# Transformer layer with latent attention and a top-2 mixture of experts

A Trainium2 kernel in raw Bass, and a series of changes to it. Each change is traced through the code, then its result is given.

Each engine runs its own program over 32 row tiles through `sections`, and raw semaphores carry every order between engines and between dependent vector steps. Matmuls mostly work on high and low half-precision parts of each operand and accumulate in the PSUM tensors `s_ps`, `t_ps` and `o_ps`, which scalar and vector empty. After attention, `ln2` writes rows to `xs2`, and pool scatters each row to two expert lists in DRAM. The expert phase then walks `NMT` = 80 list tiles: sync loads them into 8 `xg` slots, the tensor, scalar and vector engines run the expert, scalar puts the result in one of 4 `m_ys` slots, and pool scatters it to `y_exp` while counting `m_out[q]`. A last loop adds the dense rows and the two expert outputs.

## The inputs

The reference program's inputs, by name, type and shape:

~~~text
L0_attn_hidden_states: float32 [4, 1024, 256]
L0_attn_Wqa: float32 [256, 192]
L0_attn_Wqb: float32 [192, 2048]
L0_attn_Wkva: float32 [256, 128]
L0_attn_Wkvb: float32 [64, 3072]
L0_attn_Wo: float32 [2048, 256]
L0_ffn_gate_w: float32 [16, 256]
L0_ffn_w_gate_up: float32 [16, 256, 352]
L0_ffn_w_down: float32 [16, 176, 256]
L0_ffn_shared_gate_up: float32 [256, 704]
L0_ffn_shared_down: float32 [352, 256]
~~~

## The kernel

This version passes the check below. Parts that the changes do not touch are left out, as marked.

~~~python
from contextlib import ExitStack
import numpy as np
import concourse.bass as bass
from concourse import mybir
ALU = mybir.AluOpType
ACT = mybir.ActivationFunctionType
AX_X = mybir.AxisListType.X
F32, F16, BF16 = mybir.dt.float32, mybir.dt.float16, mybir.dt.bfloat16
I32, U32 = mybir.dt.int32, mybir.dt.uint32
ds = bass.ds
P = 128
B, S, D = 4, 1024, 256
H, QL, NOPE, ROPE, VD = 16, 192, 64, 64, 128
C = 64
HD = NOPE + ROPE
TB = S // P
NT = B * TB
KD = D // P
NQ = H * HD
E, I_E, TOPK = 16, 176, 2
SI = 2 * I_E
KE = 88
EPS = 1e-5
LIST = NT * P + P
DUMMY = E * LIST
NMT = (NT * P * TOPK) // P + E
ROW = 2 * D + 2
NY = TOPK * NT * P
WMAX = 64.0
HSCALE = 2.0 ** -15
GROUP = [8, 4, 2, 2, 1, 1, 1, 1]
UNITS = [H // g for g in GROUP]
UB = sum(UNITS)
UPRE = [sum(UNITS[:i]) for i in range(TB)]
LN_STEPS = 15
NEWTON = 3
SEED = 1597463007.0
A_Q, A_KV, A_O, A_SG, A_SD, A_R, A_GU, A_D = range(8)
class Tile:
    def __init__(self, off, b=None):
        self.off, self.b = off, b
        self.i = off % TB
    def at(self, k):
        return Tile(self.off + k, self.b)
    def count(self, per, k):
        return per * self.off + k if self.b is None else self.b * (per * TB) + (per * self.off + k)
    def pair(self, per):
        n = per * (self.off // 2 + 1)
        return n if self.b is None else self.b * (per * TB // 2) + n
    def units(self, per, u, k):
        n = per * (UB * (self.off // TB) + UPRE[self.i]) + k
        n = n + per * u
        return n if self.b is None else self.b * (per * UB) + n
    def row(self):
        return P * self.off if self.b is None else self.b * (P * TB) + P * self.off
    def exists(self):
        return self.b is not None or 0 <= self.off < NT
class Steps:
    def __init__(self, eng, sem, per, first):
        self.eng, self.sem, self.per, self.first, self.n = eng, sem, per, first, 0
    def do(self, ins, after_wait=None):
        self.n += 1
        assert self.n <= self.per
        ins.then_inc(self.sem, 1)
        self.eng.wait_ge(self.sem, self.first(self.per, self.n))
        if after_wait is not None:
            after_wait(self.eng)
PEEL = 4
def sections(eng, emit):
    for off in range(PEEL):
        emit(Tile(off))
    with eng.Fori(0, B - 1) as b:
        for off in range(PEEL, PEEL + TB):
            emit(Tile(off, b))
    for off in range((B - 1) * TB + PEEL, NT + 2):
        emit(Tile(off))
def build(nc, x, wqaT, wqb_peT, wqb_nopeT, wkva, wkT, wvT, wo, gateT, wgu, wd, wsg, wsd,
# ... lines 78 to 80 left out
    with ctx:
        def sb(name, shape, dt):
            return ctx.enter_context(nc.sbuf_tensor(name, shape, dt))
        def sem(name):
            return ctx.enter_context(nc.semaphore(name))
        lists = nc.dram_tensor("lists", [DUMMY + P, ROW], F16, kind="Internal").ap()
        y_exp = nc.dram_tensor("y_exp", [NY, D], F32, kind="Internal").ap()
        dense = nc.dram_tensor("dense", [NT * P, D], F32, kind="Internal").ap()
# ... lines 89 to 122 left out
        NPE = (H + 1) * ROPE
# ... lines 124 to 163 left out
        s_ps = ctx.enter_context(nc.psum_tensor("s_ps", [P, 4, 512], F32))
        t_ps = ctx.enter_context(nc.psum_tensor("t_ps", [P, 2, 512], F32))
        o_ps = ctx.enter_context(nc.psum_tensor("o_ps", [P, 2, 512], F32))
# ... lines 167 to 194 left out
        def cut(view, at, *shape):
            n = int(np.prod(shape))
            v = view[:, at:at + n]
            return (v.rearrange("p (a b) -> p a b", a=shape[0]) if len(shape) == 2 else v), at + n
# ... lines 199 to 210 left out
        QLB = QL - P
        SPLITS = [
# ... lines 213 to 219 left out
        N_EARLY = 8
# ... lines 221 to 224 left out
        GC = 4
        gu_w = work[:, 0:GC * 2 * I_E].rearrange("p (e j) -> p e j", e=GC)
        d_w = work[:, GC * 2 * I_E:GC * (2 * I_E + D)].rearrange("p (e j) -> p e j", e=GC)
        XB, YB = 8, 4
        def carve(view, at, shape, dt):
            words = int(np.prod(shape)) * (2 if dt == F16 else 4) // 4
            v = view[:, at:at + words]
            v = v if dt == F32 else v.bitcast(dt)
            names_ = "abcd"[:len(shape)]
            sizes = dict(zip(names_, shape))
            return v.rearrange(f"p ({' '.join(names_)}) -> p {' '.join(names_)}", **sizes), at + words
# ... lines 236 to 246 left out
        CT = 2
# ... lines 248 to 262 left out
        t_exp = sb("t_exp", [1, NMT], F32)
        tab = sb("tab", [1, 2, NMT], I32)
        free_i = sb("free_i", [1, E], I32)
        pad, _ = carve(hT[:, :, :, :].rearrange("p a k n -> p (a k n)").bitcast(F32), 0, (ROW,), F16)
        w_s = sb("w_s", [P, NT], F32)
        w_k = sb("w_k", [P, NT, TOPK], F32)
        w_t = sb("w_t", [P, NT], F32)
        def own_wait(eng):
            eng.sem_inc(s.passed, 1)
        block = ctx.enter_context(nc.Block())
        @block.sync
        def _(sp):
            def load(dst, src, done):
                sp.dma_start(dst, src).then_inc(done, 16)
            load(r_nopeT[0:NOPE], wqb_nopeT, s.w_a)
            load(r_wkT[0:NOPE], wkT, s.w_a)
# ... lines 279 to 295 left out
            def store_dense(t):
                sp.wait_ge(s.dense_done, t.count(1, 1))
                own_wait(sp)
                sp.dma_start(dense[ds(t.row(), P), :], den[:, t.off % 2, :]).then_inc(stored[t.off % 2], 16)
            def section(t):
                p, n3 = t.at(-1), t.at(3)
                if p.exists() and n3.exists():
                    sp.wait_ge(s.x1_done, p.count(1, 1))
                    own_wait(sp)
                if n3.exists():
                    sp.dma_start(x_sb[:, n3.off % 4, :], x[ds(n3.row(), P), :]).then_inc(xin[n3.off % 4], 16)
                if t.at(-2).exists():
                    store_dense(t.at(-2))
            sp.wait_ge(s.lo_made, len(SPLITS))
            for k in range(KD):
                load(gu_raw[:, k], wgu_v[:, k], s.w_gu)
            for k in range(2):
                load(d_raw[0:KE, k], wd_v[:, k], s.w_d)
            sections(sp, section)
            sp.wait_ge(s.used_ready, 1)
            sp.dma_start(lists[DUMMY:DUMMY + P, :], pad[:, :]).then_inc(s.pads, 16)
            for e in range(E):
                row = sp.value_load(free_i[0:1, e:e + 1], min_val=0, max_val=DUMMY - P)
                sp.dma_start(lists[ds(row, P), :], pad[:, :]).then_inc(s.pads, 16)
            sp.wait_ge(s.pads, 16 * (E + 1))
            for par in range(2):
                sp.wait_ge(scattered[par], 16 * TOPK * NT // 2)
            sp.wait_ge(s.tab_ready, 1)
            def expert_rows(n, q):
                row = sp.value_load(tab[0:1, 0, ds(n, 1)], min_val=0, max_val=DUMMY)
                sp.dma_start(xg[:, q, :], lists[ds(row, P), :]).then_inc(xg_in[q], 16)
            for q in range(XB):
                expert_rows(q, q)
            with sp.Fori(1, NMT // XB) as m:
                for q in range(XB):
                    sp.wait_ge(m_out[q], m * 16)
                    own_wait(sp)
                    expert_rows(m * XB + q, q)
            for q in range(XB):
                sp.wait_ge(m_out[q], 16 * (NMT // XB))
            for par in range(2):
                sp.wait_ge(stored[par], 16 * NT // 2)
            def rows(a, first):
                return a[ds(first, CT * P), :].rearrange("(c p) n -> p c n", p=P)
            NC = NT // CT
            with sp.Fori(0, NC // 2) as m:
                for q in range(2):
                    first = m * (2 * CT * P) + q * CT * P
                    sp.wait_ge(s.c_sum, m * 2 + q + 1)
                    own_wait(sp)
                    sp.dma_start(c_in[:, q, 0], rows(dense, first)).then_inc(c_loaded[q], 16)
                    sp.dma_start(c_in[:, q, 1], rows(y_exp, first)).then_inc(c_loaded[q], 16)
                    sp.dma_start(c_in[:, q, 2], rows(y_exp, first + NT * P)).then_inc(c_loaded[q], 16)
        def rank_pairs(i):
            return [(g, j) for g in range(GROUP[i]) for j in range(i + 1)]
        def s_off(i, g):
            return g * (P if i == 0 else 2 * P if i == 1 else 512)
        def att_loop(eng, t, unit):
            n = UNITS[t.i]
# ... lines 355 to 358 left out
            elif rounds > 1:
                with eng.Fori(0, rounds) as k:
                    unit(k * 2, 0, True)
                    unit(k * 2 + 1, 1, True)
# ... lines 363 to 365 left out
        def _(pe_):
            def mm(o, a, b, start, stop):
                return pe_.matmul(o, a, b, start=start, stop=stop)
            pe_.wait_ge(s.w_a, 16 * N_EARLY)
            for h in range(H):
                mm(o_ps[:, h // 8, (h % 8) * C:(h % 8 + 1) * C], r_nopeT[0:NOPE, h, 0:P], r_wkT[0:NOPE, h, :], True, True)
                last = mm(t_ps[0:QLB, h // 8, (h % 8) * C:(h % 8 + 1) * C], r_nopeT[0:NOPE, h, P:QL],
                          r_wkT[0:NOPE, h, :], True, True)
            last.then_inc(s.qb_made, 1)
            pe_.wait_ge(s.qb_copied, 1)
            for m in range(KD):
                for c in range(NQ // 512):
                    src = r_qb if c < 2 else r_pe
                    cc = slice((c % 2) * 512, (c % 2) * 512 + 512)
                    if m:
# ... lines 381 to 384 left out
            for hp in range(H // 2):
                bank = (o_ps if hp % 4 < 2 else t_ps)[:, hp % 2, 0:D]
                if hp >= 4:
                    pe_.wait_ge(s.wo_copied, hp - 3)
# ... lines 389 to 401 left out
            def split_product(o, lhs, rhs, done):
                n = len(done)
                first = True
                for k in done:
                    for a, b in ((0, 0), (0, 1), (1, 0)):
                        last = mm(o, lhs(a, k), rhs(b, k), first, k == done[-1] and a == 1)
                        first = False
                return last
# ... lines 410 to 442 left out
            def scores(t, u, par):
                i, G = t.i, GROUP[t.i]
                L = (i + 1) * P
# ... lines 446 to 456 left out
            def attention(t):
                n, p = t.at(1), t.at(-1)
                i, G = t.i, GROUP[t.i]
                L = (i + 1) * P
# ... lines 461 to 467 left out
                if p.exists():
                    pe_.wait_ge(s.x1_done, p.count(1, 1))
                if t.at(-2).exists():
                    pe_.wait_ge(s.slot_done, t.at(-2).count(1, 1))
# ... lines 472 to 525 left out
                def rows(k):
                    return min(P, SI - k * P)
# ... lines 528 to 551 left out
            pe_.wait_ge(s.tab_ready, 1)
            def xg_transposes(n, q, par, m):
                pe_.wait_ge(xg_in[q], m * 16 + 16)
                for a in range(2):
                    for k in range(KD):
                        last = pe_.transpose(tt[par][:, (2 * a + k) * P:(2 * a + k + 1) * P],
                                             xg[:, q, a * D + k * P:a * D + (k + 1) * P], id16[:, :])
                last.then_inc(s.m_xT, 1)
            def expert_up(n, par):
                e = pe_.value_load(tab[0:1, 1, ds(n, 1)], min_val=0, max_val=E - 1)
                pe_.wait_ge(s.m_xTs, n + 1)
                for g in range(2):
                    last = split_product(s_ps[:, 2 * par + g, 0:I_E], lambda a, k: xgT[:, par, a, k, :],
                                         lambda b, k: wgu_sb[:, k, ds(e, 1), b, g * I_E:(g + 1) * I_E], list(range(KD)))
                last.then_inc(s.m_gu, 1)
            def h_transposes(n, par):
                pe_.wait_ge(s.m_hi, n + 1)
                pe_.wait_ge(s.m_lo, n + 1)
                for a in range(2):
                    for k in range(2):
                        last = pe_.transpose(ot[0][0:KE, (2 * a + k) * P:(2 * a + k + 1) * P],
                                             m_hs[:, par, a, k * KE:(k + 1) * KE], id16[:, :])
                last.then_inc(s.m_hT, 1)
            def expert_down(n):
                e = pe_.value_load(tab[0:1, 1, ds(n, 1)], min_val=0, max_val=E - 1)
                pe_.wait_ge(s.m_hTs, n + 1)
                pe_.wait_ge(s.m_y, n + 1)
                split_product(o_ps[:, 1, 0:D], lambda a, k: m_hT_sb[:, a, k, :],
                              lambda b, k: wd_sb[0:KE, k, ds(e, 1), b, :], list(range(2))).then_inc(s.m_down, 1)
            xg_transposes(0, 0, 0, 0)
            xg_transposes(1, 1, 1, 0)
            expert_up(0, 0)
            xg_transposes(2, 2, 0, 0)
            expert_up(1, 1)
            xg_transposes(3, 3, 1, 0)
            with pe_.Fori(0, NMT // XB - 1) as m:
                for q in range(XB):
                    n = m * XB + q
                    h_transposes(n, q % 2)
                    expert_up(n + 2, q % 2)
                    xg_transposes(n + 4, (q + 4) % XB, q % 2, m + (q + 4) // XB)
                    expert_down(n)
            for n in range(NMT - XB, NMT):
                h_transposes(n, n % 2)
                if n + 2 < NMT:
                    expert_up(n + 2, n % 2)
                if n + 4 < NMT:
                    xg_transposes(n + 4, (n + 4) % XB, n % 2, (n + 4) // XB)
                expert_down(n)
        @block.scalar
        def _(act):
            def copy(o, i):
                return act.copy(o, i)
            act.wait_ge(s.qb_made, 1)
            copy(r_qb[:, 0, :], o_flat)
            copy(r_qb[0:QLB, 1, :], t_ps[0:QLB, :, :].rearrange("p a n -> p (a n)")).then_inc(s.qb_copied, 1)
            for m in range(KD):
                for c in range(NQ // 512):
                    act.wait_ge(s.wq_made, m * 4 + c + 1)
                    copy(r_wq[:, m, c * 512:(c + 1) * 512], s_ps[:, c, :]).then_inc(s.wq_copied, 1)
            for hp in range(H // 2):
                act.wait_ge(s.wo_made, hp + 1)
                copy(r_out[:, hp, :], (o_ps if hp % 4 < 2 else t_ps)[:, hp % 2, 0:D]).then_inc(s.wo_copied, 1)
            act.wait_ge(s.scales, 1)
            for raw, hi, lo, rows, col in SPLITS:
                act.activation(hi[0:rows], raw[0:rows], ACT.Copy, scale=winv[0:rows, col:col + 1]).then_inc(s.hi_made, 1)
            def x_copy(n):
                act.wait_ge(s.xT_made, n.count(1, 1))
                copy(xT[:, :, :, :].rearrange("p a k n -> p (a k n)"), tt[0][:, 0:4 * P]).then_inc(s.xT_ready, 1)
            def q_copies(n):
                act.wait_ge(s.q_made, n.count(5, 1))
                copy(pe[:, H, :], t_ps[:, 1, C:2 * C])
                copy(ks[:, 0, 0:C], t_ps[:, 1, 0:C]).then_inc(s.hi_q, 1)
                for g in range(2):
                    act.wait_ge(s.q_made, n.count(5, 2 + g))
                    last = copy(pe[:, 8 * g:8 * g + 8, :], s_ps[:, 2 + g, :].rearrange("p (h r) -> p h r", r=ROPE))
                last.then_inc(s.pe_ready, 1)
                for g in range(2):
                    act.wait_ge(s.q_made, n.count(5, 4 + g))
                    copy(qs[:, 0, 8 * g:8 * g + 8, 0:NOPE],
                         s_ps[:, g, :].rearrange("p (h r) -> p h r", r=NOPE)).then_inc(s.hi_q, 1)
            def rope_hi(n):
                act.wait_ge(s.rope_done, n.count(1, 1))
                copy(ks[:, 0, C:HD], rot[:, H, :])
                copy(qs[:, 0, :, NOPE:HD], rot[:, 0:H, :]).then_inc(s.hi_rope, 1)
            def qT_copies(n):
                par = n.off % 2
                act.wait_ge(s.qT_made, n.count(5, 1))
                copy(qT[:, par, 0, 0:1024], tt[0]).then_inc(s.qT_act, 1)
                act.wait_ge(s.qT_made, n.count(5, 3))
                copy(qT[:, par, 1, 0:1024], st[2]).then_inc(s.qT_act, 1)
                act.wait_ge(s.qT_made, n.count(5, 5))
                copy(kT[:, :, n.i * P:(n.i + 1) * P], tt[0][:, 0:2 * P].rearrange("p (a n) -> p a n", a=2)).then_inc(s.qT_act, 1)
            def out_hi(p):
                act.wait_ge(s.o_ready, p.count(1, 1))
                copy(os_[:, 0, :], o_sb[:, :]).then_inc(s.hi_o, 1)
            def oT_copy(p):
                act.wait_ge(s.oT_made, p.count(2, 1))
                copy(oT[:, 0, :, :].rearrange("p k n -> p (k n)"), ot[0]).then_inc(s.oT_act, 1)
            def attention(t):
                i, G = t.i, GROUP[t.i]
                L = (i + 1) * P
                n_p = len(rank_pairs(i))
                flat = s_ps[:, :, :].rearrange("p a n -> p (a n)")
                def exps(u, par):
                    act.wait_ge(s.max_ready, t.units(1, u, 1))
                    for g in range(G):
                        base = 1024 * par + s_off(i, g)
                        last = act.activation(probs[:, g * L:(g + 1) * L], flat[:, base:base + L], ACT.Exp,
                                              bias=nmax[:, par, g:g + 1], scale=f_att,
                                              accum_out=ssum[:, t.off % 2, ds(u * G + g, 1)])
                    last.then_inc(s.exp_done, 1)
                def unit(u, par, more):
                    for g in range(2):
                        w = P * min(4, n_p - 4 * g)
                        act.wait_ge(s.p_made, t.units(2, u, g + 1))
                        copy(pT[:, 0, g, 0:w], t_ps[:, g, 0:w]).then_inc(s.hi_p, 1)
                    if more or par == 0:
                        exps(u + 1, 1 - par)
                exps(0, 0)
                att_loop(act, t, unit)
            def shared_act(p):
                act.wait_ge(s.x2T_made, p.count(1, 1))
                copy(x2T[:, :, :, :].rearrange("p a k n -> p (a k n)"), tt[0][:, 0:4 * P]).then_inc(s.x2T_ready, 1)
                act.wait_ge(s.gu_made, p.count(1, 1))
                act.activation(gate[:, :], s_ps[:, 0, 0:SI], ACT.Tanh, scale=f_sgh).then_inc(s.gate_done, 1)
                act.wait_ge(s.hid_done, p.count(1, 1))
                copy(hs[:, 0, :], hid[:, :]).then_inc(s.hi_h, 1)
            def hT_copy(q):
                act.wait_ge(s.hT_made, q.count(1, 1))
                w = SI - 2 * P
                src = tt[0][:, 0:6 * P].rearrange("p (a k n) -> p a k n", a=2, k=3)
                copy(hT[:, :, 0:2, :], src[:, :, 0:2, :]).then_inc(s.hT_ready, 1)
                copy(hT[0:w, :, 2, :], src[0:w, :, 2, :]).then_inc(s.hT_ready, 1)
            act.wait_ge(s.lo_made, len(SPLITS))
            x_copy(Tile(0))
# ... lines 688 to 702 left out
                if t.exists():
                    attention(t)
                if n.exists():
                    rope_hi(n)
                    qT_copies(n)
                if t.at(-1).exists():
                    shared_act(t.at(-1))
            sections(act, section)
            act.wait_ge(s.gu_scale, 1)
            for k in range(KD):
                with act.Fori(0, E // GC) as m:
                    act.wait_ge(s.gu_hi, m + (1 + k * (E // GC)))
                    act.activation(gu_w, gu_raw[:, k, ds(m * GC, GC), :], ACT.Copy, scale=winv[:, A_GU:A_GU + 1])
                    act.activation(d_w[0:KE], d_raw[0:KE, k, ds(m * GC, GC), :], ACT.Copy,
                                   scale=winv[0:KE, A_D:A_D + 1]).then_inc(s.gu_prep, 1)
            act.wait_ge(s.c_w, 1)
            act.activation(w_e[:, :, :].rearrange("p t e -> p (t e)"), w_d[:, :, :].rearrange("p t e -> p (t e)"),
                           ACT.Exp).then_inc(s.w_exp, 1)
            act.activation(w_t[:, :], w_t[:, :], ACT.Exp).then_inc(s.w_exp, 1)
            def xg_copy(n, par):
                act.wait_ge(s.m_xT, n + 1)
                copy(xgT[:, par, :, :, :].rearrange("p a k n -> p (a k n)"), tt[par][:, 0:4 * P]).then_inc(s.m_xTs, 1)
            def expert_gate(n, par):
                act.wait_ge(s.m_gu, n + 1)
                act.activation(m_g[:, :], s_ps[:, 2 * par, 0:I_E], ACT.Tanh, scale=f_guh).then_inc(s.m_gate, 1)
                act.wait_ge(s.m_hid, n + 1)
                copy(m_hs[:, par, 0, :], m_h[:, par, :]).then_inc(s.m_hi, 1)
            def y_copy(n, q, m):
                act.wait_ge(s.m_down, n + 1)
                if not (isinstance(m, int) and n < YB):
                    act.wait_ge(m_out[(q + YB) % XB], m * 16 + (0 if q < YB else 16))
                act.activation(m_ys[:, q % YB, :], o_ps[:, 1, 0:D], ACT.Copy, scale=f_ed).then_inc(s.m_y, 1)
            xg_copy(0, 0)
            xg_copy(1, 1)
            expert_gate(0, 0)
            xg_copy(2, 0)
            expert_gate(1, 1)
            xg_copy(3, 1)
            def expert_round(m, q, n):
                last = isinstance(n, int)
                if not last or n + 2 < NMT:
                    expert_gate(n + 2, q % 2)
                if not last or n + 4 < NMT:
                    xg_copy(n + 4, q % 2)
                y_copy(n, q, m)
            for q in range(XB):
                expert_round(0, q, q)
            with act.Fori(1, NMT // XB - 1) as m:
                for q in range(XB):
                    expert_round(m, q, m * XB + q)
            for q in range(XB):
                expert_round(NMT // XB - 1, q, NMT - XB + q)
            NC = NT // CT
            with act.Fori(0, NC // 2) as m:
                for q in range(2):
                    act.wait_ge(s.c_sum, m * 2 + q + 3)
                    first = m * (2 * CT * P) + q * CT * P
                    act.dma_start(out[ds(first, CT * P), :].rearrange("(c p) n -> p c n", p=P),
                                  c_o[:, q]).then_inc(c_out[q], 16)
            for q in range(2):
                act.wait_ge(c_out[q], 16 * (NC // 2 + 1))
        @block.vector
        def _(dve):
            def link(ins):
                link.n += 1
                ins.then_inc(s.prep, 1)
                dve.wait_ge(s.prep, link.n)
            link.n = 0
            def at(per, k):
                return k
            dve.wait_ge(s.c_in, 16 * 9)
            dve.tensor_copy(id16[:, :], id32[:, :])
            dve.tensor_copy(idbf[:, :], id32[:, :])
            dve.tensor_copy(maskbf[:, :], mask32[:, :])
            dve.tensor_copy(tri16[:, :], probs[:, 0:P])
            dve.memset(ones16[:, :], 1.0)
            dve.memset(ones_e[:, :], 1.0)
            dve.memset(amax[:, :], 0.0)
            link(dve.memset(amax_gu[:, :], 0.0))
            dve.tensor_scalar(used[:, :], iota_e_sb[:, :], float(LIST), None, ALU.mult)
            dve.memset(lg_all[:, :, :], 0.0).then_inc(s.c_ready, 1)
            for q in range(2):
                dve.sem_inc(c_out[q], 16)
            dve.sem_inc(s.m_y, 1)
            dve.sem_inc(s.c_sum, 2)
            dve.sem_inc(s.gu_hi, 1)
            dve.wait_ge(s.w_b, 16 * 5)
            dve.wait_ge(s.wq_copied, 8)
            dve.wait_ge(s.wo_copied, 8)
            for raw, rows, col in ((r_wq[:, :, 0:NQ], P, A_Q), (r_wq[:, :, NQ:], P, A_KV), (r_out, P, A_O),
                                   (r_wsg, P, A_SG), (r_wr, P, A_R)):
                link(dve.tensor_reduce(amax[0:rows, col:col + 1], raw.rearrange("p k n -> p (k n)") if col != A_Q and col != A_KV else raw,
                                       mybir.AxisListType.XY if col in (A_Q, A_KV) else AX_X, ALU.max, apply_absolute_value=True))
            link(dve.memset(r_wsd[SI - 2 * P:P, 2, :], 0.0))
            link(dve.tensor_reduce(amax[:, A_SD:A_SD + 1], r_wsd.rearrange("p k n -> p (k n)"), AX_X, ALU.max,
                                   apply_absolute_value=True))
            dve.sem_inc(s.amax_ready, 1)
            def scales(cols):
                link(dve.tensor_scalar(amax_all[:, cols], amax_all[:, cols], 1e-30, None, ALU.max))
                link(dve.tensor_scalar(wamp[:, cols], amax_all[:, cols], 1.0 / WMAX, None, ALU.mult))
                link(dve.reciprocal(winv[:, cols], wamp[:, cols]))
# ... lines 804 to 810 left out
            link(dve.tensor_scalar(f_sd, f_sd, wamp[:, A_SD:A_SD + 1], None, ALU.mult))
            dve.sem_inc(s.scales, 1)
            for k, (raw, hi, lo, rows, col) in enumerate(SPLITS):
                dve.wait_ge(s.hi_made, k + 1)
                dve.scalar_tensor_tensor(lo[0:rows], raw[0:rows], winv[0:rows, col:col + 1], hi[0:rows],
                                         ALU.mult, ALU.subtract).then_inc(s.lo_made, 1)
            def layernorm(t, src, k, steps_sem, done, write):
                st_ = Steps(dve, steps_sem, LN_STEPS, t.count)
                w = ln_w[:, k, :]
                st_.do(dve.bn_stats(ln_st[:, k, 0:6], src), own_wait)
                st_.do(dve.bn_aggr(ln_mv[:, k, :], ln_st[:, k, 0:6]))
                var, y, u = w[:, 0:1], w[:, 1:2], w[:, 2:3]
                st_.do(dve.tensor_scalar(var, ln_mv[:, k, 1:2], EPS, None, ALU.add))
                st_.do(dve.tensor_scalar(ln_i[:, k, :], var.bitcast(I32), 1, None, ALU.arith_shift_right))
                st_.do(dve.tensor_scalar(y.bitcast(I32), ln_i[:, k, :], -1.0, SEED, ALU.mult, ALU.add))
                for _ in range(NEWTON):
                    st_.do(dve.scalar_tensor_tensor(u, y, var, y, ALU.mult, ALU.mult))
                    st_.do(dve.tensor_scalar(u, u, -0.5, 1.5, ALU.mult, ALU.add))
                    st_.do(dve.tensor_tensor(y, y, u, ALU.mult))
                st_.do(dve.tensor_scalar(xn[:, k, :], src, ln_mv[:, k, 0:1], y, ALU.subtract, ALU.mult))
                assert st_.n == LN_STEPS
                write(xn[:, k, :])
            def ln1(t):
                par = t.off % 2
                if t.at(-2).exists():
                    dve.wait_ge(s.xT_made, t.at(-2).count(1, 1))
                dve.wait_ge(xin[t.off % 4], 16 * (t.off // 4 + 1) if t.b is None else t.b * 32 + 16 * (t.off // 4 + 1))
                def write(v):
                    dve.tensor_copy(xs[:, par, 0, :], v).then_inc(s.ln1_done, 1)
                    dve.wait_ge(s.ln1_done, t.count(2, 1))
                    dve.tensor_tensor(xs[:, par, 1, :], v, xs[:, par, 0, :], ALU.subtract).then_inc(s.ln1_done, 1)
                layernorm(t, x_sb[:, t.off % 4, :], 0, s.ln1s, s.ln1_done, write)
            def q_lo(n):
                dve.wait_ge(s.hi_q, n.count(3, 1))
                dve.tensor_tensor(ks[:, 1, 0:C], t_ps[:, 1, 0:C], ks[:, 0, 0:C], ALU.subtract).then_inc(s.lo_q, 1)
                for g in range(2):
                    dve.wait_ge(s.hi_q, n.count(3, 2 + g))
                    hs_ = slice(8 * g, 8 * g + 8)
                    dve.tensor_tensor(qs[:, 1, hs_, 0:NOPE], s_ps[:, g, :].rearrange("p (h r) -> p h r", r=NOPE),
                                      qs[:, 0, hs_, 0:NOPE], ALU.subtract).then_inc(s.lo_q, 1)
            def qT_copies(n):
                par = n.off % 2
                if n.at(-1).exists():
                    dve.wait_ge(s.o_made, n.at(-1).count(1, 1))
                dve.wait_ge(s.lo_q, n.count(3, 3))
                dve.tensor_copy(ckv[:, :, n.i, :], ks[:, :, 0:C]).then_inc(s.ckv_ready, 1)
                dve.wait_ge(s.qT_made, n.count(5, 2))
                dve.tensor_copy(qT[:, par, 0, 1024:2048], tt[1]).then_inc(s.qT_dve, 1)
                dve.wait_ge(s.qT_made, n.count(5, 4))
                dve.tensor_copy(qT[:, par, 1, 1024:2048], st[3]).then_inc(s.qT_dve, 1)
            def out_norm(p):
                dve.wait_ge(s.o_made, p.count(1, 1))
                if p.at(-1).exists():
                    dve.wait_ge(s.lo_o, p.at(-1).count(1, 1))
                dve.reciprocal(rsum[:, :], ssum[:, p.off % 2, :]).then_inc(s.o_evs, 1)
                dve.wait_ge(s.o_evs, p.count(1, 1))
                dve.tensor_tensor(o_sb[:, :].rearrange("p (h c) -> p h c", c=C), o_flat.rearrange("p (h c) -> p h c", c=C),
                                  rsum[:, :].unsqueeze(2).broadcast_to([P, H, C]), ALU.mult).then_inc(s.o_ready, 1)
            def oT_copy(p):
                dve.wait_ge(s.oT_made, p.count(2, 2))
                dve.tensor_copy(oT[:, 1, :, :].rearrange("p k n -> p (k n)"), ot[1]).then_inc(s.oT_dve, 1)
            def residual(p):
                dve.wait_ge(s.proj_made, p.count(1, 1))
                dve.scalar_tensor_tensor(x1[:, p.off % 2, :], t_ps[:, 0, 0:D], f_out, x_sb[:, p.off % 4, :],
                                         ALU.mult, ALU.add).then_inc(s.x1_done, 1)
            def attention(t):
                i, G = t.i, GROUP[t.i]
                L = (i + 1) * P
                n_p = len(rank_pairs(i))
                flat = s_ps[:, :, :].rearrange("p a n -> p (a n)")
                def maxima(u, par):
                    dve.wait_ge(s.s_made, t.units(1, u, 1))
                    w = s_off(i, 1) if G > 1 else L
                    view = flat[:, 1024 * par:1024 * par + G * w].rearrange("p (g n) -> p g n", g=G)[:, :, 0:L]
                    dve.tensor_reduce(smax[:, par, 0:G], view, AX_X, ALU.max).then_inc(s.maxs, 1)
                    dve.wait_ge(s.maxs, t.units(1, u, 1))
                    dve.tensor_scalar(nmax[:, par, 0:G], smax[:, par, 0:G], f_natt, None, ALU.mult).then_inc(s.max_ready, 1)
                def unit(u, par, more):
                    for g in range(2):
                        w = P * min(4, n_p - 4 * g)
                        dve.wait_ge(s.hi_p, t.units(2, u, g + 1))
                        dve.tensor_tensor(pT[:, 1, g, 0:w], t_ps[:, g, 0:w], pT[:, 0, g, 0:w],
                                          ALU.subtract).then_inc(s.lo_p, 1)
                    if more:
                        maxima(u + 2, par)
                maxima(0, 0)
                maxima(1, 1)
                att_loop(dve, t, unit)
            def ln2(p):
                par = p.off % 2
                if p.at(-2).exists():
                    dve.wait_ge(scattered[par], p.at(-2).pair(32))
                def write(v):
                    k = p.count
                    row = xs2[:, par]
                    dve.tensor_copy(row[:, 0, 0:D], v).then_inc(s.ln2_done, 1)
                    dve.wait_ge(s.ln2_done, k(3, 1))
                    dve.tensor_tensor(row[:, 0, D:2 * D], v, row[:, 0, 0:D], ALU.subtract).then_inc(s.ln2_done, 1)
                    dve.wait_ge(s.ln2_done, k(3, 2))
                    dve.tensor_copy(row[:, 1, 0:2 * D], row[:, 0, 0:2 * D])
                    dve.tensor_copy(row[:, :, 2 * D:ROW].bitcast(I32).rearrange("p k o -> p (k o)"), dest_f[:, :]).then_inc(s.ln2_done, 1)
                    dve.wait_ge(s.ln2_done, k(3, 3))
                    dve.tensor_scalar(dest_f[:, :], dest_f[:, :], float(P), None, ALU.add)
                dve.wait_ge(s.x1_done, p.count(1, 1))
                layernorm(p, x1[:, par, :], 1, s.ln2s, s.ln2_done, write)
            def hidden(p):
                dve.wait_ge(s.gate_done, p.count(1, 1))
                dve.scalar_tensor_tensor(hid[:, :], gate[:, :], 1.0, s_ps[:, 0, 0:SI], ALU.add, ALU.mult).then_inc(s.hids, 1)
                dve.wait_ge(s.hids, p.count(1, 1))
                dve.scalar_tensor_tensor(hid[:, :], hid[:, :], HSCALE, s_ps[:, 1, 0:SI], ALU.mult, ALU.mult).then_inc(s.hid_done, 1)
                dve.wait_ge(s.hi_h, p.count(1, 1))
                dve.tensor_tensor(hs[:, 1, :], hid[:, :], hs[:, 0, :], ALU.subtract).then_inc(s.lo_h, 1)
            def tile_at(ap, p):
                return ap[:, ds(p.off if p.b is None else p.b * TB + p.off, 1), :].rearrange("p a n -> p (a n)")
            def router(p):
                par = p.off % 2
                st_ = Steps(dve, s.route_s, 6, p.count)
                lg_t, top_t = lg[:, par, :], top8[:, par, :]
                dve.wait_ge(s.lgt_made, p.count(1, 1))
                st_.do(dve.tensor_scalar(lg_t, t_ps[:, 1, 0:E], wamp[:, A_R:A_R + 1], None, ALU.mult), own_wait)
                st_.do(dve.max(top_t, lg_t), own_wait)
                st_.do(dve.max_index(top_ix[:, par, :], top_t, lg_t))
# ... lines 933 to 938 left out
            def slots(q):
                par = q.off % 2
                dve.wait_ge(s.down_made, q.count(1, 1))
                if q.at(-2).exists():
                    dve.wait_ge(stored[par], q.at(-2).pair(16))
                dve.scalar_tensor_tensor(den[:, par, :], t_ps[:, 1, D:2 * D], f_sd, x1[:, par, :], ALU.mult, ALU.add).then_inc(s.dense_done, 1)
                st_ = Steps(dve, s.slot_s, 5, q.count)
                st_.do(dve.tensor_tensor(place[:, :], t_ps[:, 1, 0:E], used[:, :], ALU.add))
                st_.do(dve.tensor_tensor(used[:, :], used[:, :], t_ps[:, 1, E:2 * E], ALU.add))
                for k in range(TOPK):
                    st_.do(dve.tensor_tensor_reduce(place_k[:, :], pick[:, par, k, :], place[:, :], 1.0, 0.0, ALU.mult, ALU.add,
# ... lines 950 to 952 left out
                st_.do(dve.tensor_copy(slot[:, par, :], slot_f[:, :]))
                dve.sem_inc(s.slot_done, 1)
            ln1(Tile(0))
            ln1(Tile(1))
# ... lines 957 to 1014 left out
            NG = E // GC
            for k in range(KD):
                with dve.Fori(0, NG) as m:
                    dve.wait_ge(s.gu_prep, m + (1 + k * NG))
                    dve.tensor_copy(wgu_sb[:, k, ds(m * GC, GC), 0, :], gu_w).then_inc(s.gu_amax, 1)
                    dve.tensor_copy(wd_sb[0:KE, k, ds(m * GC, GC), 0, :], d_w[0:KE]).then_inc(s.gu_amax, 1)
                    dve.wait_ge(s.gu_amax, m * 2 + (3 + k * 2 * NG))
                    dve.tensor_tensor(wgu_sb[:, k, ds(m * GC, GC), 1, :], gu_w, wgu_sb[:, k, ds(m * GC, GC), 0, :], ALU.subtract)
                    dve.tensor_tensor(wd_sb[0:KE, k, ds(m * GC, GC), 1, :], d_w[0:KE],
                                      wd_sb[0:KE, k, ds(m * GC, GC), 0, :], ALU.subtract).then_inc(s.gu_hi, 1)
            dve.wait_ge(s.gu_hi, 1 + KD * NG)
            dve.sem_inc(s.gu_lo, 1)
# ... lines 1027 to 1029 left out
            def expert_hidden(n, par):
                dve.wait_ge(s.m_gate, n + 1)
                dve.scalar_tensor_tensor(m_m[:, :], m_g[:, :], 1.0, s_ps[:, 2 * par, 0:I_E], ALU.add, ALU.mult).then_inc(s.m_q, 1)
                dve.wait_ge(s.m_q, n + 1)
                dve.scalar_tensor_tensor(m_h[:, par, :], m_m[:, :], HSCALE, s_ps[:, 2 * par + 1, 0:I_E], ALU.mult,
                                         ALU.mult).then_inc(s.m_hid, 1)
                dve.wait_ge(s.m_hi, n + 1)
                dve.tensor_tensor(m_hs[:, par, 1, :], m_h[:, par, :], m_hs[:, par, 0, :], ALU.subtract).then_inc(s.m_lo, 1)
            def hT_copy(n):
                dve.wait_ge(s.m_hT, n + 1)
                dve.tensor_copy(m_hT_sb[:, :, :, :].rearrange("p a k n -> p (a k n)"), ot[0][0:KE, 0:4 * P]).then_inc(s.m_hTs, 1)
# ... lines 1041 to 1047 left out
            for n in range(NMT - XB, NMT):
                hT_copy(n)
                if n + 2 < NMT:
                    expert_hidden(n + 2, n % 2)
            dve.wait_ge(s.w_exp, 2)
            link(dve.tensor_reduce(w_s[:, :], w_e[:, :, :], AX_X, ALU.add))
            link(dve.reciprocal(w_k[:, :, 0], w_s[:, :]))
            link(dve.tensor_tensor(w_k[:, :, 1], w_k[:, :, 0], w_t[:, :], ALU.mult))
            NC = NT // CT
# ... lines 1057 to 1070 left out
        def _(pool):
            pool.wait_ge(s.amax_ready, 1)
            pool.partition_all_reduce(amax_all[:, 0:6], amax[:, 0:6], P, bass.bass_isa.ReduceOp.max).then_inc(s.amax_reduced, 1)
            def rope(n):
                st_ = Steps(pool, s.rope_s, 3, n.count)
                cos_b = cos_sb[:, n.i, :].unsqueeze(1).broadcast_to([P, H + 1, ROPE])
                pool.wait_ge(s.pe_ready, n.count(1, 1))
                st_.do(pool.tensor_tensor(rot, pe, cos_b, ALU.mult))
                for k in range(2):
                    sin_b = sin_sb[:, n.i, k:ROPE:2].unsqueeze(1).broadcast_to([P, H + 1, ROPE // 2])
                    st_.do(pool.tensor_tensor(rot2[:, :, k:ROPE:2], pe[:, :, 1 - k:ROPE:2], sin_b, ALU.mult))
                pool.tensor_tensor(rot, rot, rot2, ALU.add).then_inc(s.rope_done, 1)
            def rope_lo(n):
                pool.wait_ge(s.hi_rope, n.count(1, 1))
                pool.tensor_tensor(ks[:, 1, C:HD], rot[:, H, :], ks[:, 0, C:HD], ALU.subtract)
                pool.tensor_tensor(qs[:, 1, :, NOPE:HD], rot[:, 0:H, :], qs[:, 0, :, NOPE:HD], ALU.subtract).then_inc(s.lo_rope, 1)
            def out_lo(p):
                pool.wait_ge(s.hi_o, p.count(1, 1))
                pool.tensor_tensor(os_[:, 1, :], o_sb[:, :], os_[:, 0, :], ALU.subtract).then_inc(s.lo_o, 1)
            def scatter(q):
                par = q.off % 2
                pool.wait_ge(s.slot_done, q.count(1, 1))
                own_wait(pool)
                for k in range(TOPK):
                    pool.indirect_dma_start(lists, bass.IndirectOffsetOnAxis(slot[:, par, k:k + 1], 0), xs2[:, par, k, :],
                                            None).then_inc(scattered[par], 16)
            rope(Tile(0))
            rope_lo(Tile(0))
            def section(t):
                n = t.at(1)
                if t.at(-1).exists():
                    out_lo(t.at(-1))
                if n.exists():
                    rope(n)
                if t.at(-2).exists():
                    scatter(t.at(-2))
                if n.exists():
                    rope_lo(n)
            sections(pool, section)
            pool.wait_ge(s.gu_amax, 1)
            pool.partition_all_reduce(amax_all[:, 6:8], amax[:, 6:8], P, bass.bass_isa.ReduceOp.max).then_inc(s.gu_red, 1)
            def send(n, q):
                pool.wait_ge(s.m_y, n + 2)
                own_wait(pool)
                pool.indirect_dma_start(y_exp, bass.IndirectOffsetOnAxis(xg[:, q, 2 * D:ROW].bitcast(I32), 0), m_ys[:, q % YB, :],
                                        None, bounds_check=NY - 1, oob_is_err=False).then_inc(m_out[q], 16)
            with pool.Fori(0, NMT // XB) as m:
                for q in range(XB):
                    send(m * XB + q, q)
def kernel(**inputs):
# ... lines 1121 to 1132 left out
    arrays = {
# ... lines 1134 to 1151 left out
        "iota_e": np.tile(np.arange(E, dtype=np.float32), (P, 1)),
        "iota_k": np.tile((np.arange(NT, dtype=np.float32) * P), (P, E, 1)),
# ... lines 1154 to 1157 left out
    aps = [nc.dram_tensor(n, a.shape, mb.dt.from_np(a.dtype), kind="ExternalInput").ap() for n, a in arrays.items()]
    out = nc.dram_tensor("layer_out", (NT * P, D), F32, kind="ExternalOutput").ap()
# ... lines 1160 to 1163 left out
~~~

## The check

Each version is built for the chip and then run in the instruction-level simulator with its race detector on. The run must end, and the outputs must be finite and agree with the reference within bounds. A version can fail by a data race (a PSUM bank conflict among them), a semaphore race, a deadlock, NaN or inf, wrong values, a read of memory that it has not written, or a refusal by the build. The simulator fills memory that was never written with NaN and refuses most reads of bytes that still belong to an earlier tile.

## Change 1, to the kernel above

~~~diff
--- before.py
+++ after.py
@@ -781,6 +781,8 @@
             link(dve.memset(amax_gu[:, :], 0.0))
             dve.tensor_scalar(used[:, :], iota_e_sb[:, :], float(LIST), None, ALU.mult)
             dve.memset(lg_all[:, :, :], 0.0).then_inc(s.c_ready, 1)
+            for q in range(4):
+                dve.sem_inc(m_out[q], 16)
             for q in range(2):
                 dve.sem_inc(c_out[q], 16)
             dve.sem_inc(s.m_y, 1)
@@ -911,7 +913,6 @@
                     dve.tensor_copy(row[:, :, 2 * D:ROW].bitcast(I32).rearrange("p k o -> p (k o)"), dest_f[:, :]).then_inc(s.ln2_done, 1)
                     dve.wait_ge(s.ln2_done, k(3, 3))
                     dve.tensor_scalar(dest_f[:, :], dest_f[:, :], float(P), None, ALU.add)
-                dve.wait_ge(s.x1_done, p.count(1, 1))
                 layernorm(p, x1[:, par, :], 1, s.ln2s, s.ln2_done, write)
             def hidden(p):
                 dve.wait_ge(s.gate_done, p.count(1, 1))
~~~

Vector adds 16 to `m_out[0]` through `m_out[3]` at startup, and `ln2` no longer waits on `s.x1_done` before its `layernorm`. Two things are to be checked: whether every wait on `m_out` in sync and in `y_copy` still implies that the `send` it stands for has completed, and whether `bn_stats` in `ln2` reads `x1` only after `residual` has finished writing it.

`send` adds 16 to `m_out[q]` when its scatter out of `m_ys` has landed, and it takes its offsets from `xg[:, q, 2 * D:ROW]`. Sync reloads that slot after `sp.wait_ge(m_out[q], m * 16)`. With 16 already in `m_out[0]` to `m_out[3]`, round 1 passes for q = 0 to 3 with no send done, and `y_copy` of tile 4 finds its 16 in `m_out[0]` too. Those waits no longer stand for a send. Sync arrives there only after both `scattered` counts reach 512, so after every row of `ln2` has been scattered; `ln2` is met first.

`residual(p)` writes `x1[:, p.off % 2, :]` on vector and posts `s.x1_done`. `bn_stats` in `ln2(p)` reads the same slot on vector. The remaining wait, on `scattered[par]`, counts scatters up to tile p - 2, and the wait inside `st_.do` follows `bn_stats`. For the last row tile, which no `attention` follows, only program order joins write and read. The Trainium skill's VectorE page says that the drain between vector instructions does not make a read-after-write safe, so `bn_stats` races with `residual` on `x1`.

Verdict: it fails with a data race.

Result: the version failed with a data race.

~~~text
RaceCondition: Single-core race (core 0)
READ(x1) without proper synchronization with prior op WRITE(x1) which is DVE instruction #3512, but this READ is only synchronized with DVE instructions through #3511.
Prior Instruction I-27408 : DVE TensorScalarPtr wait:S[proj_made]>=32 out=[dt.float32@x1_set+256:[[512, 128], [1, 256]]] in=[dt.float32@t_ps_set:[[1024, 128], [1, 256]], dt.float32@fac_set+2:[[8, 128], [1, 1]], dt.float32@x_sb_set+768:[[1024, 128], [1, 256]]] op0=AluOpType.mult reverse0=False op1=AluOpType.add reverse1=False apply_transpose=False is_tensor_scalar_addr=False is_scalar_tensor_tensor=True is_tensor_tensor_scan=False negate_second_output=False  update:S[x1_done]++1
[cut]
~~~

## Change 2, to the kernel above

~~~diff
--- before.py
+++ after.py
@@ -321,16 +321,12 @@
             for par in range(2):
                 sp.wait_ge(scattered[par], 16 * TOPK * NT // 2)
             sp.wait_ge(s.tab_ready, 1)
-            def expert_rows(n, q):
-                row = sp.value_load(tab[0:1, 0, ds(n, 1)], min_val=0, max_val=DUMMY)
-                sp.dma_start(xg[:, q, :], lists[ds(row, P), :]).then_inc(xg_in[q], 16)
-            for q in range(XB):
-                expert_rows(q, q)
-            with sp.Fori(1, NMT // XB) as m:
+            with sp.Fori(0, NMT // XB) as m:
                 for q in range(XB):
                     sp.wait_ge(m_out[q], m * 16)
                     own_wait(sp)
-                    expert_rows(m * XB + q, q)
+                    row = sp.value_load(tab[0:1, 0, ds(m * XB + q, 1)], min_val=0, max_val=DUMMY)
+                    sp.dma_start(xg[:, q, :], lists[ds(row, P), :]).then_inc(xg_in[q], 16)
             for q in range(XB):
                 sp.wait_ge(m_out[q], 16 * (NMT // XB))
             for par in range(2):
~~~

The sync engine's separate first round of `expert_rows` is folded into its loop, which now starts at 0 with the load written inline. Two things are to be checked: whether the wait on `m_out[q]` for `m * 16` lets the first round through before any `send`, and whether each later round still overwrites `xg[:, q, :]` only after the `send` that used it has completed.

Sync's loop now runs m = 0 to 9 over q = 0 to 7, so `tab` index `m * XB + q` takes each of the 80 values once. In round 0 the threshold `m * 16` is 0, which a semaphore at 0 already meets, so the eight first loads go out before any `send`. Each adds 16 to `xg_in[q]`, the amount that `xg_transposes` with round 0 waits for. The first round therefore neither blocks nor loses a count.

For m of 1 or more, `m_out[q]` at `m * 16` means m completed sends on slot q, the last one for tile `(m - 1) * XB + q`, which used the slot's old contents. That `send` read the offsets in `xg`, and it had waited for `s.m_y`. `y_copy` behind `s.m_y` waits for `s.m_down`, which follows `s.m_xTs` and thus the transposes out of `xg`. Both readers of the slot are done before the load is issued. A second send on a slot needs that reload first, so two never mix their counts, and the closing wait for 160 matches ten sends.

Verdict: it passes the check.

Result: the version passed the check.

## Change 3, to the kernel above

~~~diff
--- before.py
+++ after.py
@@ -595,8 +595,6 @@
                 h_transposes(n, n % 2)
                 if n + 2 < NMT:
                     expert_up(n + 2, n % 2)
-                if n + 4 < NMT:
-                    xg_transposes(n + 4, (n + 4) % XB, n % 2, (n + 4) // XB)
                 expert_down(n)
         @block.scalar
         def _(act):
@@ -620,8 +618,8 @@
                 copy(xT[:, :, :, :].rearrange("p a k n -> p (a k n)"), tt[0][:, 0:4 * P]).then_inc(s.xT_ready, 1)
             def q_copies(n):
                 act.wait_ge(s.q_made, n.count(5, 1))
+                copy(ks[:, 0, 0:C], t_ps[:, 1, 0:C]).then_inc(s.hi_q, 1)
                 copy(pe[:, H, :], t_ps[:, 1, C:2 * C])
-                copy(ks[:, 0, 0:C], t_ps[:, 1, 0:C]).then_inc(s.hi_q, 1)
                 for g in range(2):
                     act.wait_ge(s.q_made, n.count(5, 2 + g))
                     last = copy(pe[:, 8 * g:8 * g + 8, :], s_ps[:, 2 + g, :].rearrange("p (h r) -> p h r", r=ROPE))
@@ -718,7 +716,6 @@
             act.wait_ge(s.c_w, 1)
             act.activation(w_e[:, :, :].rearrange("p t e -> p (t e)"), w_d[:, :, :].rearrange("p t e -> p (t e)"),
                            ACT.Exp).then_inc(s.w_exp, 1)
-            act.activation(w_t[:, :], w_t[:, :], ACT.Exp).then_inc(s.w_exp, 1)
             def xg_copy(n, par):
                 act.wait_ge(s.m_xT, n + 1)
                 copy(xgT[:, par, :, :, :].rearrange("p a k n -> p (a k n)"), tt[par][:, 0:4 * P]).then_inc(s.m_xTs, 1)
~~~

The last `xg_transposes` calls on the tensor engine and the `Exp` over `w_t` are removed, and two copies in `q_copies` are swapped. Two things are to be checked: whether `s.w_exp` still reaches the 2 that vector waits for before `w_s` and `w_k`, and whether `s.m_xT` still reaches `n + 1` for every `xg_copy` the scalar engine makes.

Vector waits `dve.wait_ge(s.w_exp, 2)`, and only the `Exp` over `w_e` still posts it, so the count stops at 1. On the tensor engine `s.m_xT` gets 4 from the calls before the loop and 72 inside it, 76 in all, while `xg_copy` of tile 76 waits for 77. Both places would stall, but they lie in the expert phase, after all sections.

`q_copies` runs in the projection phase, long before. `t_ps` is `[P, 2, 512]` in F32, so `t_ps[:, 1, :]` is 2048 bytes per partition: one bank. Scalar now posts `s.hi_q` on the copy of `t_ps[:, 1, 0:C]` and only then issues the copy of `t_ps[:, 1, C:2 * C]`. In `q_lo` vector waits for that first `s.hi_q` and reads `t_ps[:, 1, 0:C]`. The count covers the first copy alone, so vector's read and scalar's second read meet in one bank on all 128 partitions, unordered. The Trainium skill's PSUM page counts two reads by different engines in one bank and quadrant as a collision, whatever their columns.

Verdict: it fails with a data race.

Result: the version failed with a data race.

~~~text
PsumBankConflict: PSUM bank conflict (core 0): DVE READ(t_ps) and the earlier Activation READ(t_ps) both use PSUM bank 5, partitions 0-31, and nothing orders them: the earlier instruction is Activation instruction #27 and engine DVE is only synchronized with Activation instructions through #26. Two engines may not access one 2048-byte PSUM bank within the same 32-partition quadrant at the same time, reads included and whether or not their bytes overlap (here partitions 0-127 on Activation and 0-127 on DVE): the bank is one single-ported RAM per partition and the hardware does not arbitrate. On trn2 the NEFF runs to completion and NRT reports TRAINIUM_NC_ERROR_TYPE_PSUM_COLLISION (NRT_EXEC_COMPLETED_WITH_ERR, code 1004), a colliding read can return corrupted data and a colliding Activation or DVE write is mostly dropped; measured for every pairing of a PE write, an Activation read or write and a DVE read or write in one block, clean across quadrants and across banks. Order the two with a semaphore wait, or put them on different banks. (neuron-cc's scheduler fences such pairs, in a pass concourse does not run; Tile serializes the accesses to each PSUM bank.)
[cut]
~~~

## Change 4, to the kernel above

~~~diff
--- before.py
+++ after.py
@@ -330,7 +330,8 @@
                 for q in range(XB):
                     sp.wait_ge(m_out[q], m * 16)
                     own_wait(sp)
-                    expert_rows(m * XB + q, q)
+                    row = sp.value_load(tab[0:1, 0, ds(m * XB + q, 1)], min_val=0, max_val=DUMMY)
+                    sp.dma_start(xg[:, q, :], lists[ds(row, P), :]).then_inc(xg_in[q], 16)
             for q in range(XB):
                 sp.wait_ge(m_out[q], 16 * (NMT // XB))
             for par in range(2):
@@ -729,8 +730,7 @@
                 copy(m_hs[:, par, 0, :], m_h[:, par, :]).then_inc(s.m_hi, 1)
             def y_copy(n, q, m):
                 act.wait_ge(s.m_down, n + 1)
-                if not (isinstance(m, int) and n < YB):
-                    act.wait_ge(m_out[(q + YB) % XB], m * 16 + (0 if q < YB else 16))
+                act.wait_ge(m_out[(q + YB) % XB], m * 16 + (0 if q < YB else 16))
                 act.activation(m_ys[:, q % YB, :], o_ps[:, 1, 0:D], ACT.Copy, scale=f_ed).then_inc(s.m_y, 1)
             xg_copy(0, 0)
             xg_copy(1, 1)
@@ -738,20 +738,18 @@
             xg_copy(2, 0)
             expert_gate(1, 1)
             xg_copy(3, 1)
-            def expert_round(m, q, n):
-                last = isinstance(n, int)
-                if not last or n + 2 < NMT:
+            with act.Fori(0, NMT // XB - 1) as m:
+                for q in range(XB):
+                    n = m * XB + q
                     expert_gate(n + 2, q % 2)
-                if not last or n + 4 < NMT:
                     xg_copy(n + 4, q % 2)
-                y_copy(n, q, m)
-            for q in range(XB):
-                expert_round(0, q, q)
-            with act.Fori(1, NMT // XB - 1) as m:
-                for q in range(XB):
-                    expert_round(m, q, m * XB + q)
-            for q in range(XB):
-                expert_round(NMT // XB - 1, q, NMT - XB + q)
+                    y_copy(n, q, m)
+            for n in range(NMT - XB, NMT):
+                if n + 2 < NMT:
+                    expert_gate(n + 2, n % 2)
+                if n + 4 < NMT:
+                    xg_copy(n + 4, n % 2)
+                y_copy(n, n % XB, n // XB)
             NC = NT // CT
             with act.Fori(0, NC // 2) as m:
                 for q in range(2):
~~~

Scalar's expert rounds become one loop from 0 plus a tail, `y_copy` always waits on `m_out`, and sync's looped `expert_rows` call is inlined. Two things are to be checked: whether every `y_copy` wait is satisfiable and covers the `send` that last read its `m_ys` slot, and whether loop and tail issue `expert_gate`, `xg_copy` and `y_copy` once per tile in the order their semaphores count.

Tile n - 4 used the same `m_ys` slot as tile n, because `YB` is 4. For q below 4 its list slot is q + 4 in round m - 1, and `m * 16` on `m_out[q + 4]` counts m sends, that tile last. For q of 4 or more it is slot q - 4 in round m, and `m * 16 + 16` counts m + 1 sends, again that tile last. For m = 0 and q below 4 the threshold is 0 and passes. `send` of tile n - 4 needs `s.m_y` at n - 2; vector's initial 1 plus n - 3 copies through tile n - 4 give it, so no wait depends on itself.

Before the loop stand `xg_copy` 0 to 3 and `expert_gate` 0 and 1. Nine rounds issue gates 2 to 73, `xg_copy` 4 to 75 and `y_copy` 0 to 71. The tail adds gates 74 to 79, `xg_copy` 76 to 79 and `y_copy` 72 to 79 with m = 9. Each runs once, ascending, and `q % 2` equals the parity of n. Sync's inlined load keeps its index, slot and increment.

Verdict: it passes the check.

Result: the version passed the check.

## Change 5, on top of change 4

~~~diff
--- before.py
+++ after.py
@@ -321,12 +321,7 @@
             for par in range(2):
                 sp.wait_ge(scattered[par], 16 * TOPK * NT // 2)
             sp.wait_ge(s.tab_ready, 1)
-            def expert_rows(n, q):
-                row = sp.value_load(tab[0:1, 0, ds(n, 1)], min_val=0, max_val=DUMMY)
-                sp.dma_start(xg[:, q, :], lists[ds(row, P), :]).then_inc(xg_in[q], 16)
-            for q in range(XB):
-                expert_rows(q, q)
-            with sp.Fori(1, NMT // XB) as m:
+            with sp.Fori(0, NMT // XB) as m:
                 for q in range(XB):
                     sp.wait_ge(m_out[q], m * 16)
                     own_wait(sp)
~~~

The sync engine drops `expert_rows` and its separate first round, and its loop of expert row loads now starts at 0. Two things are to be checked: whether the loop loads every tile once, with `tab` index, `xg` slot and `xg_in` count matching `xg_transposes`, and whether the `m_out[q]` wait passes in round 0 and afterwards protects `xg[:, q, :]` until its `send` is done.

In the version it starts from, the loop body already holds the `value_load` and `dma_start`, indexed by `m * XB + q`. With m from 0 to 9 and q from 0 to 7 the index runs through 0 to 79 once. Slot q receives ten loads of 16, so `xg_in[q]` ends at 160. On the tensor engine tiles 0 to 3 wait for 16, tile 8 is slot 0 with round 1 and waits for 32, and tiles 76 to 79 are slots 4 to 7 with round 9 and wait for 160. Index, slot and count agree.

The round 0 threshold on `m_out[q]` is 0, so the first eight loads pass with no send done. In a later round m the threshold is `m * 16`. Pool adds 16 per `send`, so it means that the send of tile `(m - 1) * XB + q` has landed. That send read its offsets from the slot, and it waited for `s.m_y`, which follows `s.m_down` and, before that, `s.m_xT` of the same tile. Transposes and offset reads both end before the overwrite.

Verdict: it passes the check.

Result: the version passed the check.

## Change 6, to the kernel above

~~~diff
--- before.py
+++ after.py
@@ -729,8 +729,7 @@
                 copy(m_hs[:, par, 0, :], m_h[:, par, :]).then_inc(s.m_hi, 1)
             def y_copy(n, q, m):
                 act.wait_ge(s.m_down, n + 1)
-                if not (isinstance(m, int) and n < YB):
-                    act.wait_ge(m_out[(q + YB) % XB], m * 16 + (0 if q < YB else 16))
+                act.wait_ge(m_out[(q + YB) % XB], m * 16 + (0 if q < YB else 16))
                 act.activation(m_ys[:, q % YB, :], o_ps[:, 1, 0:D], ACT.Copy, scale=f_ed).then_inc(s.m_y, 1)
             xg_copy(0, 0)
             xg_copy(1, 1)
~~~

In `y_copy` the condition that skipped the `m_out` wait for the first `YB` tiles is removed, so every call waits. Two things are to be checked: whether the thresholds for tiles below `YB` are met before any `send` has run, and whether for all later tiles the wait names the `send` that last read `m_ys[:, q % YB, :]`.

The removed condition was false only when m is an integer and n is below 4, which is `expert_round(0, q, q)` for q = 0 to 3. Those calls now wait on `m_out[4]` to `m_out[7]` for `m * 16 + 0` with m = 0. A threshold of 0 is met by a semaphore at its starting value, so the four copies proceed with no `send` done. Nothing in `m_ys` needs protecting then, since each of its four slots is being filled for the first time.

For every later tile the wait is the same line as in the kernel above. Tile 4 uses slot 0 and waits for 16 on `m_out[0]`, the send of tile 0. Tile 8 has m = 1 and q = 0, and waits for 16 on `m_out[4]`, the send of tile 4. Tile 79 has m = 9 and q = 7, and waits for 160 on `m_out[3]`, ten sends of slot 3, the last for tile 75. In each case the named send is of tile n - 4, the previous user of `m_ys[:, q % YB, :]`, and `send` waits on nothing but `s.m_y`, which an earlier `y_copy` posts.

Verdict: it passes the check.

Result: the version passed the check.
